# A change to a kernel

A Trainium2 kernel in raw Bass. Each change is traced through the code before it is run; then its result is given, and at the end why.

## The inputs

The reference program's inputs, by name, type and shape:

~~~text
L0_attn_x: float32 [4, 2048, 256]
L0_attn_weight_qkv: float32 [256, 768]
L0_attn_out_w: float32 [256, 256]
L0_attn_out_b: float32 [256]
L0_ffn_W_r: float32 [256, 256]
L0_ffn_W_k: float32 [256, 256]
L0_ffn_W_v: float32 [256, 256]
L0_ffn_mu_r: float32 [256]
L0_ffn_mu_k: float32 [256]
~~~

## The kernel

This version passes the check below. Parts that the changes do not touch are left out, as marked.

~~~python
from contextlib import ExitStack
import concourse.bass as bass
from concourse import mybir
F32 = mybir.dt.float32
F32R = mybir.dt.float32r
F16 = mybir.dt.float16
ALU = mybir.AluOpType
ACT = mybir.ActivationFunctionType
P = 128
BLK = 512
EPS = 1e-5
def sandwich(nc, x, w_qkv, out_w, out_b, w_r, w_k, w_v, mu_r, mu_k, out):
    NB, N, D = x.shape
    LOW = D // 4
    HALVES = D // P
    NJ = N // BLK
    NT = BLK // P
    NC = N // BLK
    NKT = N // P
# ... lines 20 to 25 left out
    xb = x.rearrange("b (j t p) d -> b j p t d", p=P, t=NT)
    ob = out.rearrange("b (j t p) d -> b j p t d", p=P, t=NT)
    ctx = ExitStack()
    with ctx:
# ... lines 30 to 35 left out
        ident = sb("ident", [P, P])
        QK, OUT, KEY, REC, VAL = range(5)
        wt_hi = sb("wt_hi", [P, 5, HALVES, D], F32R)
        wt_lo = sb("wt_lo", [P, 5, HALVES, D], F32R)
        w_half = sb("w_half", [P, 3 * D], F16)
        bias_row = sb("bias_row", [P, D])
        mu = sb("mu", [P, 2, HALVES])
        one_minus_mu = sb("one_minus_mu", [P, 2, HALVES])
        minus_half = sb("minus_half", [P, NT])
        eps = sb("eps", [P, NT])
        zeros = sb("zeros", [P, NT])
# ... lines 47 to 59 left out
        probs = sb("probs", [P, NT, N])
# ... lines 61 to 69 left out
        x_res = sb("x_res", [P, NT, D])
        res = sb("res", [P, NT, D])
        att = sb("att", [P, NT, D])
        gate = sb("gate", [P, NT, D])
        st = sb("st", [P, NT, 6])
        mv = sb("mv", [P, NT, 2])
        var_eps = sb("var_eps", [P, NT])
        rstd = sb("rstd", [P, NT])
        minus_mean = sb("minus_mean", [P, NT])
        shift = sb("shift", [P, NT])
        gst = sb("gst", [P, NT, 6])
        gmv = sb("gmv", [P, NT, 2])
        gvar_eps = sb("gvar_eps", [P, NT])
        grstd = sb("grstd", [P, NT])
        gminus_mean = sb("gminus_mean", [P, NT])
        gshift = sb("gshift", [P, NT])
        xt = sb("xt", [P, HALVES, BLK + 1])
        tmp = sb("tmp", [P, 2, HALVES, BLK])
        mixed = sb("mixed", [P, 2, HALVES, BLK])
        xm_hi = sb("xm_hi", [P, 2, HALVES, BLK], F32R)
        xm_lo = sb("xm_lo", [P, 2, HALVES, BLK], F32R)
        yk_hi = sb("yk_hi", [P, HALVES, BLK], F32R)
        yk_lo = sb("yk_lo", [P, HALVES, BLK], F32R)
        S = [bank(f"S{i}") for i in range(4)]
        T = S
        Y = [bank(f"Y{i}") for i in range(HALVES)]
        M = [bank(f"M{i}") for i in range(2)]
        def f32(ap):
            return ap.bitcast(F32)
        def pair(ap):
            return ap.rearrange("p (t d) -> p t d", t=2)
# ... lines 101 to 114 left out
        pv_done = sem("pv_done"); y_hi_made = sem("y_hi_made"); y_lo_made = sem("y_lo_made")
        sum_made = sem("sum_made"); inv_made = sem("inv_made"); o_done = sem("o_done"); att_made = sem("att_made")
        res_in = sem("res_in"); stored = sem("stored")
        stats = sem("stats"); moments = sem("moments"); eps_added = sem("eps_added"); mean_turned = sem("mean_turned")
        rstd_made = sem("rstd_made"); shift_made = sem("shift_made")
        att_normed = sem("att_normed"); res_made = sem("res_made"); mix_in_made = sem("mix_in_made")
        mix_in_turned = sem("mix_in_turned"); xt_made = sem("xt_made"); carried = sem("carried")
        prev_part = sem("prev_part"); mixed_made = sem("mixed_made"); xm_hi_made = sem("xm_hi_made")
        xm_lo_made = sem("xm_lo_made")
        key_done = sem("key_done"); relu_made = sem("relu_made"); sq_made = sem("sq_made"); sq_hi_made = sem("sq_hi_made")
        sq_lo_made = sem("sq_lo_made")
        rec_done = sem("rec_done"); rec_exp = sem("rec_exp"); rec_plus = sem("rec_plus"); rec_made = sem("rec_made")
        val_done = sem("val_done"); gated_made = sem("gated_made")
        g_stats = sem("g_stats"); g_moments = sem("g_moments"); g_eps_added = sem("g_eps_added")
        g_mean_turned = sem("g_mean_turned"); g_rstd_made = sem("g_rstd_made"); g_shift_made = sem("g_shift_made")
        g_normed = sem("g_normed"); out_made = sem("out_made")
        waited = sem("waited")
        EXPS = NT + 1
        stage_qkv = [probs[:, 0, h * 3 * D:(h + 1) * 3 * D] for h in range(HALVES)]
        stage_w = probs[:, 1, :].rearrange("p (w h c) -> p w h c", w=4, h=HALVES)
        STAGED = (out_w, w_k, w_r, w_v)
# ... lines 136 to 141 stand in the diff
            def load_x(b, i):
                n = x_in[i]
                sp.dma_start(xin[:, i, :, 0:LOW], xb[b, i, :, :, D - LOW:D]).then_inc(n, 16)
# ... lines 145 to 153 stand in the diff
            sp.dma_start(stage_qkv[0][LOW:P, :], w_qkv[0:LOW, :]).then_inc(qkv_in, 16)
            sp.dma_start(stage_qkv[1], w_qkv[LOW:D - LOW, :]).then_inc(qkv_in, 16)
            load_x(0, 0)
            load_x(0, 1)
            for i, w in enumerate(STAGED):
                sp.dma_start(stage_w[:, i], w.rearrange("(h p) c -> p h c", p=P)).then_inc(w_in, 16)
            for i in range(2, NJ):
                load_x(0, i)
            sp.dma_start(bias_row[:, :], out_b.rearrange("(a n) -> a n", a=1).broadcast_to([P, D])).then_inc(vec_in, 16)
            for i, m in enumerate((mu_r, mu_k)):
                for h in range(HALVES):
                    sp.dma_start(mu[:, i, h:h + 1], m[h * P:(h + 1) * P].rearrange("(p a) -> p a", a=1)).then_inc(vec_in, 16)
            sp.dma_start(x_res[:, :, :], xb[0, 0]).then_inc(res_in, 16)
            with sp.Fori(0, NB - 1) as b:
                sp.wait_ge(x_turned, (b + 1) * NJ)
                sp.wait_ge(v_lo_made, (b + 1) * NJ)
                for i in range(NJ):
                    load_x(b + 1, i)
                with sp.Fori(0, NJ - 1) as j:
                    block_io(b * NJ + j, (b, j), (b, j + 1))
# ... lines 174 to 181 stand in the diff
            pool.memset(minus_half[:, :], -0.5).then_inc(consts_made, 1)
            pool.memset(eps[:, :], EPS).then_inc(consts_made, 1)
            pool.memset(zeros[:, :], 0.0).then_inc(consts_made, 1)
            pool.wait_ge(ident_zero, 1)
            pool.affine_select(out=ident[:, :], in_=ident[:, :], compare_op=ALU.not_equal, fill=1.0, base=0,
                               pattern=[[-1, P]], channel_multiplier=1).then_inc(ident_made, 1)
            pool.wait_ge(consts_made, 3)
            def rsqrt(p, i):
                n = p * 2 + i
                pool.wait_ge(moments, (n + 1) * NT)
                pool.tensor_tensor(var_eps[:, :], mv[:, :, 1], eps[:, :], ALU.add).then_inc(eps_added, 1)
                if i == 0:
                    pool.tensor_tensor(minus_mean[:, :], zeros[:, :], mv[:, :, 0], ALU.subtract).then_inc(mean_turned, 1)
                pool.wait_ge(eps_added, n + 1)
                pool.tensor_tensor(rstd[:, :], var_eps[:, :], minus_half[:, :], ALU.pow).then_inc(rstd_made, 1)
                if i == 0:
                    pool.wait_ge(rstd_made, n + 1)
                    pool.wait_ge(mean_turned, p + 1)
                    pool.tensor_tensor(shift[:, :], minus_mean[:, :], rstd[:, :], ALU.mult).then_inc(shift_made, 1)
            def gate_rsqrt(p):
                pool.wait_ge(g_moments, (p + 1) * NT)
                pool.tensor_tensor(gvar_eps[:, :], gmv[:, :, 1], eps[:, :], ALU.add).then_inc(g_eps_added, 1)
                pool.tensor_tensor(gminus_mean[:, :], zeros[:, :], gmv[:, :, 0], ALU.subtract).then_inc(g_mean_turned, 1)
                pool.wait_ge(g_eps_added, p + 1)
                pool.tensor_tensor(grstd[:, :], gvar_eps[:, :], minus_half[:, :], ALU.pow).then_inc(g_rstd_made, 1)
                pool.wait_ge(g_rstd_made, p + 1)
                pool.wait_ge(g_mean_turned, p + 1)
                pool.tensor_tensor(gshift[:, :], gminus_mean[:, :], grstd[:, :], ALU.mult).then_inc(g_shift_made, 1)
            def pre_rsqrt(n, i):
                pool.wait_ge(pre_moments, (n + 1) * NT)
                pool.tensor_tensor(pvar_eps[:, i, :], pmv[:, i, :, 1], eps[:, :], ALU.add).then_inc(pre_eps, 1)
                pool.wait_ge(pre_eps, n + 1)
                pool.tensor_tensor(prstd[:, i, :], pvar_eps[:, i, :], minus_half[:, :], ALU.pow).then_inc(pre_rstd, 1)
            def split_low(p, i):
                for h in range(HALVES):
                    pool.wait_ge(xm_hi_made, p * 4 + 2 * i + h + 1)
                    pool.tensor_tensor(xm_lo[:, i, h, :], mixed[:, i, h, :], f32(xm_hi[:, i, h, :]),
                                       ALU.subtract).then_inc(xm_lo_made, 1)
            def values_low(b, blocks):
                for i in blocks:
                    tiles = slice(i * NT, (i + 1) * NT)
# ... lines 223 to 225 left out
            def finish(p):
                gate_rsqrt(p)
                for t in range(NT):
                    pool.wait_ge(g_normed, p * NT + t + 1)
                    pool.tensor_tensor(gate[:, t, :], gate[:, t, :], res[:, t, :], ALU.add).then_inc(out_made, 1)
# ... lines 231 to 237 left out
            def score_stage(g, post, older, first):
                if older:
                    finish(g - 2)
                if first is not None:
                    values_low(first, range(0, NJ // 2))
                if post:
                    add_attention(g - 1)
                if first is not None:
                    values_low(first, range(NJ // 2, NJ))
            def carry(p, next_first):
                if next_first:
                    pool.memset(xt[:, :, 0:1], 0.0).then_inc(carried, 1)
                else:
                    pool.tensor_copy(xt[:, :, 0:1], xt[:, :, BLK:BLK + 1]).then_inc(carried, 1)
            def value_stage(g, post, next_x, next_first):
                p = g - 1
                if next_x is not None:
                    pre_rsqrt(next_x[0] * NJ + next_x[1], next_x[1])
                if post:
                    split_low(p, 0)
                if next_x is not None:
                    pre_rsqrt(next_x[0] * NJ + next_x[1] + 1, next_x[1] + 1)
                if post:
                    split_low(p, 1)
                    carry(p, next_first)
                    for m in range(HALVES):
                        pool.wait_ge(sq_made, p * 2 + m + 1)
                        pool.wait_ge(sq_hi_made, p * 2 + m + 1)
                        pool.tensor_tensor(yk_lo[:, m, :], mixed[:, 1, m, :], f32(yk_hi[:, m, :]),
                                           ALU.subtract).then_inc(sq_lo_made, 1)
            for i in range(NJ):
                pre_rsqrt(i, i)
            pool.memset(xt[:, :, 0:1], 0.0).then_inc(carried, 1)
            score_stage(0, False, False, 0)
            value_stage(0, False, None, False)
            score_stage(1, True, False, None)
            value_stage(1, True, None, False)
            with pool.Fori(0, NB - 1) as b:
                for j in range(2, NJ):
                    score_stage(b * NJ + j, True, True, None)
                    value_stage(b * NJ + j, True, (b + 1, (j - 2) * XPER), False)
                score_stage(b * NJ + NJ, True, True, b + 1)
                value_stage(b * NJ + NJ, True, None, True)
                score_stage(b * NJ + NJ + 1, True, True, None)
                value_stage(b * NJ + NJ + 1, True, None, False)
# ... lines 283 to 291 stand in the diff
                return act.activation(out_, in_, ACT.Copy)
            def round_low(n, i, again=True):
                act.wait_ge(pre_normed, (n + 1) * NT)
                if again:
                    act.wait_ge(xn_made, n)
                copy(x_half[:, :, :], xin[:, i, :, 0:P]).then_inc(x_half_made, 1)
                act.wait_ge(x_half_made, n + 1)
                copy(xin[:, i, :, 0:P], x_half[:, :, :]).then_inc(xn_made, 1)
            def x_out_low(n, i, banks):
                act.wait_ge(x_turned, n + 1)
                copy(xt_low[:, i * BLK:(i + 1) * BLK], banks[0][:, :]).then_inc(xt_low_made, 1)
            def x_out_high(i, banks):
                copy(xt_hi[:, i * BLK:(i + 1) * BLK], banks[1][:, :]).then_inc(xt_hi_made, 1)
            def x_out(n, i, banks):
                x_out_low(n, i, banks)
                x_out_high(i, banks)
            def query_out(g, m, banks):
                act.wait_ge(q_done, g * HALVES + m + 1)
                copy(q_hi[:, m, :], banks[m][:, :]).then_inc(q_hi_made, 1)
# ... lines 311 to 313 left out
            def attention_out(p):
                act.wait_ge(pv_done, (p + 1) * NKT)
                for m in range(HALVES):
                    copy(yk_hi[:, m, :], Y[m][:, :]).then_inc(y_hi_made, 1)
# ... lines 318 to 327 left out
            def gate_norm(p):
                act.wait_ge(g_shift_made, p + 1)
                for t in range(NT):
                    act.activation(gate[:, t, :], gate[:, t, :], ACT.Identity, bias=gshift[:, t:t + 1],
                                   scale=grstd[:, t:t + 1]).then_inc(g_normed, 1)
            def attention_norm(p):
                act.wait_ge(shift_made, p + 1)
                for t in range(NT):
                    act.activation(att[:, t, :], att[:, t, :], ACT.Identity, bias=shift[:, t:t + 1],
                                   scale=rstd[:, t:t + 1]).then_inc(att_normed, 1)
            def before(p, i):
                for h in range(HALVES):
                    act.wait_ge(xt_made, p * 2 + h + 1)
                    act.activation(tmp[:, i, h, :], xt[:, h, 0:BLK], ACT.Copy,
                                   scale=one_minus_mu[:, i, h:h + 1]).then_inc(prev_part, 1)
            def split_high(p, i):
                for h in range(HALVES):
                    act.wait_ge(mixed_made, p * 4 + 2 * i + h + 1)
                    copy(xm_hi[:, i, h, :], mixed[:, i, h, :]).then_inc(xm_hi_made, 1)
            def mix_in_out(p):
                act.wait_ge(carried, p + 1)
                for h in range(HALVES):
                    act.wait_ge(mix_in_turned, p * 2 + h + 1)
                    copy(xt[:, h, 1:BLK + 1], M[h][:, :]).then_inc(xt_made, 1)
            def relu(p):
                act.wait_ge(mixed_made, p * 4 + 4)
                for m in range(HALVES):
                    act.wait_ge(key_done, p * 2 + m + 1)
                    act.activation(tmp[:, 1, m, :], M[m][:, :], ACT.Relu).then_inc(relu_made, 1)
            def squares(p):
                act.wait_ge(xm_lo_made, p * 4 + 4)
                for m in range(HALVES):
                    act.wait_ge(relu_made, p * 2 + m + 1)
                    act.activation(mixed[:, 1, m, :], tmp[:, 1, m, :], ACT.Square).then_inc(sq_made, 1)
                    act.activation(yk_hi[:, m, :], tmp[:, 1, m, :], ACT.Square).then_inc(sq_hi_made, 1)
            def receptance(p):
                for i in range(2):
                    act.wait_ge(rec_done, p * 2 + i + 1)
                    act.activation(tmp[:, 0, i, :], M[i][:, :], ACT.Exp, scale=-1.0).then_inc(rec_exp, 1)
            def score_stage(g, post, older, first):
                if post and first is None:
                    attention_out(g - 1)
                if first is not None:
                    x_out(first * NJ + 2, 2, Y)
                    x_out(first * NJ + 3, 3, M)
                if older:
                    gate_norm(g - 2)
                if first is not None:
                    for i in range(NJ):
                        copy(v_hi[:, i * NT:(i + 1) * NT, :], xin[:, i, :, :]).then_inc(v_hi_made, 1)
                for t in range(NT - 1):
                    if post and t == 1:
                        attention_norm(g - 1)
                    row_exp(g, t)
                softmax_exp(g, NT - 1, slice(0, BLK), part_sum[:, 0:1])
# ... lines 383 to 423 left out
            copy(w_half[:, :], stage_qkv[0]).then_inc(w_half_made, 1)
            act.wait_ge(w_half_made, 1)
            copy(stage_qkv[0], w_half[:, :]).then_inc(w_rounded, 1)
            def weight_turned(i):
                act.wait_ge(w_turned, i + 1)
                copy(turned_w[:, i], pair(W_BANKS[i][:, :])).then_inc(w_copied, 1)
            def weight_high(w, bank):
                copy(wt_hi[:, w], pair(bank[:, :])).then_inc(w_hi_made, 1)
# ... lines 432 to 448 left out
            score_stage(0, False, False, 0)
            value_stage(0, False, None, True)
            score_stage(1, True, False, None)
            act.wait_ge(mu_made, 1)
            value_stage(1, True, None, True)
            with act.Fori(0, NB - 1) as b:
                for j in range(2, NJ):
                    score_stage(b * NJ + j, True, True, None)
                    value_stage(b * NJ + j, True, (b + 1, (j - 2) * XPER), j + 1 < NJ, b + 1 if j + 1 == NJ else None)
                next_batch(b + 1)
                score_stage(b * NJ + NJ, True, True, b + 1)
                value_stage(b * NJ + NJ, True, None, True)
                score_stage(b * NJ + NJ + 1, True, True, None)
                value_stage(b * NJ + NJ + 1, True, None, True)
# ... lines 463 to 481 stand in the diff
                return dve.tensor_tensor(out_lo, psum, f32(hi), ALU.subtract)
            def pre_stat(b, i):
                dve.wait_ge(x_in[i], (b + 1) * 48)
                for t in range(NT):
                    dve.bn_stats(pst[:, i, t, :], xin[:, i, t, :]).then_inc(pre_stats, 1)
                dve.wait_ge(pre_stats, (b * NJ + i + 1) * NT)
                dve.sem_inc(waited, 1)
                for t in range(NT):
                    dve.bn_aggr(pmv[:, i, t, :], pst[:, i, t, :]).then_inc(pre_moments, 1)
            def pre_norm(b, i):
                dve.wait_ge(pre_rstd, b * NJ + i + 1)
                for t in range(NT):
                    o = xin[:, i, t, :]
                    dve.tensor_scalar(o, o, pmv[:, i, t, 0:1], prstd[:, i, t:t + 1],
                                      ALU.subtract, ALU.mult).then_inc(pre_normed, 1)
            def x_low(n, i, banks):
                cols = slice(i * BLK, (i + 1) * BLK)
                dve.wait_ge(xt_hi_made, n + 1)
                low_part(xt_lo[:, cols], banks[1][:, :], xt_hi[:, cols]).then_inc(xt_lo_made, 1)
            def queries_low(g, banks):
                for m in range(HALVES):
                    dve.wait_ge(q_hi_made, g * HALVES + m + 1)
                    low_part(q_lo[:, m, :], banks[m][:, :], q_hi[:, m, :]).then_inc(q_lo_made, 1)
# ... lines 505 to 518 left out
            def attention_low(p):
                for m in range(HALVES):
                    dve.wait_ge(y_hi_made, p * 2 + m + 1)
                    low_part(yk_lo[:, m, :], Y[m][:, :], yk_hi[:, m, :]).then_inc(y_lo_made, 1)
# ... lines 523 to 528 left out
            def attention(p, t):
                dve.wait_ge(o_done, p * 2 + t // 2 + 1)
                dve.wait_ge(inv_made, p + 1)
                dve.scalar_tensor_tensor(out=att[:, t, :], in0=M[t // 2][:, (t % 2) * D:(t % 2 + 1) * D],
                                         scalar=inv_sum[:, t:t + 1], in1=bias_row[:, :],
                                         op0=ALU.mult, op1=ALU.add).then_inc(att_made, 1)
            def tile_moments(p, i):
                dve.wait_ge(stats, (p * 2 + i + 1) * NT)
                dve.sem_inc(waited, 1)
                for t in range(NT):
                    dve.bn_aggr(mv[:, t, :], st[:, t, :]).then_inc(moments, 1)
            def attention_stat(p, t):
                dve.wait_ge(att_made, p * NT + t + 1)
                dve.bn_stats(st[:, t, :], att[:, t, :]).then_inc(stats, 1)
            def res_stat(p, t):
                dve.wait_ge(res_made, p * NT + t + 1)
                dve.bn_stats(st[:, t, :], res[:, t, :]).then_inc(stats, 1)
            def mix_in(p):
                dve.wait_ge(rstd_made, p * 2 + 2)
                for t in range(NT):
                    dve.tensor_scalar(att[:, t, :], res[:, t, :], mv[:, t, 0:1], rstd[:, t:t + 1],
                                      ALU.subtract, ALU.mult).then_inc(mix_in_made, 1)
            def mixes(p, i):
                for h in range(HALVES):
                    dve.wait_ge(prev_part, p * 4 + 2 * i + h + 1)
                    dve.scalar_tensor_tensor(out=mixed[:, i, h, :], in0=xt[:, h, 1:BLK + 1], scalar=mu[:, i, h:h + 1],
                                             in1=tmp[:, i, h, :], op0=ALU.mult, op1=ALU.add).then_inc(mixed_made, 1)
            def one_plus(p):
                for i in range(2):
                    dve.wait_ge(rec_exp, p * 2 + i + 1)
                    dve.tensor_scalar(tmp[:, 0, i, :], tmp[:, 0, i, :], 1.0, None, ALU.add).then_inc(rec_plus, 1)
            def sigmoid(p, t):
                i, cols = t // 2, slice((t % 2) * D, (t % 2 + 1) * D)
                dve.wait_ge(rec_plus, p * 2 + i + 1)
                dve.reciprocal(tmp[:, 0, i, cols], tmp[:, 0, i, cols]).then_inc(rec_made, 1)
            def gated(p, older):
                for i in range(2):
                    dve.wait_ge(val_done, p * 2 + i + 1)
                    dve.wait_ge(rec_made, p * NT + 2 * i + 2)
                    if older:
                        dve.wait_ge(stored, p * 16)
                    dve.tensor_tensor(gate[:, 2 * i:2 * i + 2, :], pair(M[i][:, :]), pair(tmp[:, 0, i, :]),
                                      ALU.mult).then_inc(gated_made, 1)
            def gated_stats(p):
                for t in range(NT):
                    dve.wait_ge(gated_made, p * 2 + t // 2 + 1)
                    dve.bn_stats(gst[:, t, :], gate[:, t, :]).then_inc(g_stats, 1)
                dve.wait_ge(g_stats, (p + 1) * NT)
                dve.sem_inc(waited, 1)
                for t in range(NT):
                    dve.bn_aggr(gmv[:, t, :], gst[:, t, :]).then_inc(g_moments, 1)
# ... lines 580 to 615 left out
            def value_stage(g, post, older, next_x, next_query, next_b=None):
# ... lines 617 to 645 left out
            def weight_low(i):
                w, src = ((QK, QK_BANK), *zip((KEY, REC, VAL), W_BANKS[4:]), (OUT, OUT_BANK))[i]
                dve.wait_ge(w_hi_made, i + 1)
                low_part(wt_lo[:, w], pair(src[:, :]), wt_hi[:, w]).then_inc(w_lo_made, 1)
# ... lines 650 to 665 left out
            dve.tensor_scalar(one_minus_mu[:, :, :], mu[:, :, :], -1.0, 1.0, ALU.mult, ALU.add).then_inc(mu_made, 1)
            score_stage(0, False, False, 0)
            value_stage(0, False, False, None, True)
            score_stage(1, True, False, None)
            value_stage(1, True, False, None, True)
            with dve.Fori(0, NB - 1) as b:
                for j in range(2, NJ):
                    score_stage(b * NJ + j, True, True, None)
                    value_stage(b * NJ + j, True, True, (b + 1, (j - 2) * XPER), j + 1 < NJ,
                                b + 1 if j + 1 == NJ else None)
                next_batch(b + 1)
                score_stage(b * NJ + NJ, True, True, b + 1)
                value_stage(b * NJ + NJ, True, True, None, True)
                score_stage(b * NJ + NJ + 1, True, True, None)
                value_stage(b * NJ + NJ + 1, True, True, None, True)
# ... lines 681 to 705 stand in the diff
                pe.matmul(out_, a_hi, b_hi, start=start, stop=False)
                pe.matmul(out_, a_hi, b_lo, start=False, stop=False)
                return pe.matmul(out_, a_lo, b_hi, start=False, stop=stop)
            def two(out_, a_hi, a_lo, b, start, stop):
                pe.matmul(out_, a_hi, b, start=start, stop=False)
                return pe.matmul(out_, a_lo, b, start=False, stop=stop)
            def turn_x(n, i, banks):
                pe.wait_ge(xn_made, n + 1)
                for t in range(NT):
                    for band in range(HALVES):
                        mm = pe.transpose(banks[band][:, t * P:(t + 1) * P],
                                          xin[:, i, t, band * P:(band + 1) * P], ident[:, :])
                mm.then_inc(x_turned, 1)
            def queries(j, banks):
                tokens = bass.ds(j * BLK, BLK)
                for m in range(HALVES):
                    cols = slice(m * P, (m + 1) * P)
# ... lines 723 to 725 left out
            def next_batch(b):
                pe.wait_ge(xt_low_made, b * NJ + 1)
                pe.wait_ge(xt_lo_made, b * NJ + 1)
                pe.wait_ge(gated_made, (b * NJ - 1) * 2)
                queries(0, M)
                turn_x(b * NJ + 1, 1, S[2:])
            def scores(g, u):
# ... lines 733 to 735 left out
                rows, cols = slice(t * P, (t + 1) * P), slice(c * BLK, (c + 1) * BLK)
# ... lines 737 to 739 left out
            def turn_probs(g, kt):
# ... lines 741 to 744 left out
                for t in range(NT):
                    mm = pe.transpose(T[kt % 4][:, t * P:(t + 1) * P], probs[:, t, kt * P:(kt + 1) * P], ident[:, :])
                mm.then_inc(p_turned, 1)
            def by_rows(a_hi, a_lo, w, done):
                for t in range(NT):
                    rows = slice(t * P, (t + 1) * P)
                    for h in range(HALVES):
                        mm = three(M[t // 2][:, (t % 2) * D:(t % 2 + 1) * D], a_hi[:, h, rows], a_lo[:, h, rows],
# ... lines 753 to 755 left out
            def project_out(p):
                pe.wait_ge(y_lo_made, p * 2 + 2)
                by_rows(yk_hi, yk_lo, OUT, o_done)
            def turn_mix_in(p):
                pe.wait_ge(mix_in_made, p * NT + NT)
                for h in range(HALVES):
                    for t in range(NT):
                        mm = pe.transpose(M[h][:, t * P:(t + 1) * P], att[:, t, h * P:(h + 1) * P], ident[:, :])
                    mm.then_inc(mix_in_turned, 1)
            def mix_keys(p):
                pe.wait_ge(xm_lo_made, p * 4 + 4)
                pe.wait_ge(rec_exp, p * 2 + 2)
                for m in range(HALVES):
                    cols = slice(m * P, (m + 1) * P)
                    for h in range(HALVES):
                        mm = three(M[m][:, :], wt_hi[:, KEY, h, cols], wt_lo[:, KEY, h, cols], xm_hi[:, 1, h, :],
                                   xm_lo[:, 1, h, :], h == 0, h == HALVES - 1)
                    mm.then_inc(key_done, 1)
            def receptance(p):
                pe.wait_ge(xm_lo_made, p * 4 + 2)
                by_rows(xm_hi[:, 0], xm_lo[:, 0], REC, rec_done)
            def mix_values(p):
                pe.wait_ge(sq_lo_made, p * 2 + 2)
                by_rows(yk_hi, yk_lo, VAL, val_done)
            def score_stage(g, post, first, next_query, next_b=None):
                p = g - 1
                pe.wait_ge(q_lo_made, (g + 1) * HALVES)
                for u in range(UNITS):
                    if first is not None and 1 <= u < NC:
                        pe.wait_ge(xt_low_made, first * NJ + u + 1)
                        pe.wait_ge(xt_lo_made, first * NJ + u + 1)
                    scores(g, u)
                    if first is not None:
                        if u == 0:
                            if post:
                                pe.wait_ge(y_lo_made, p * 2 + 2)
                            turn_x(first * NJ + 2, 2, Y)
                        if u == 1:
                            turn_x(first * NJ + 3, 3, M)
                    if post and u == (2 if first is None else 3):
                        project_out(p)
                if next_query is not None:
                    queries(next_query, M)
                if next_b is not None:
                    turn_x(next_b * NJ, 0, M)
            def value_stage(g, post, first, next_query, next_b=None):
# ... lines 802 to 834 left out
            def turn_weight(i):
                for h in range(HALVES):
                    for e in range(HALVES):
                        mm = pe.transpose(W_BANKS[i][:, h * D + e * P:h * D + (e + 1) * P],
                                          sources[i][e][:, h * P:(h + 1) * P], ident[:, :])
                mm.then_inc(w_turned, 1)
            def multiply_weights(a, b, to):
                pe.wait_ge(w_copied, b + 1)
                for e in range(HALVES):
                    for h in range(HALVES):
                        mm = pe.matmul(to[:, e * D:(e + 1) * D], turned_w[:, a, h, e * P:(e + 1) * P],
                                       turned_w[:, b, h, :], start=h == 0, stop=h == HALVES - 1)
                mm.then_inc(w_multiplied, 1)
# ... lines 848 to 862 left out
            value_stage(0, False, 0, 1)
            score_stage(1, True, None, 2)
            value_stage(1, True, None, 2)
            with pe.Fori(0, NB - 1) as b:
                for j in range(2, NJ):
                    following = j + 1 if j + 1 < NJ else None
                    next_b = b + 1 if following is None else None
                    score_stage(b * NJ + j, True, None, following, next_b)
                    value_stage(b * NJ + j, True, None, following, next_b)
                next_batch(b + 1)
                score_stage(b * NJ + NJ, True, b + 1, 1)
                value_stage(b * NJ + NJ, True, b + 1, 1)
                score_stage(b * NJ + NJ + 1, True, None, 2)
                value_stage(b * NJ + NJ + 1, True, None, 2)
            for j in range(2, NJ):
# ... lines 878 to 889 stand in the diff
    import numpy as np
    import concourse.bacc as bacc
    from concourse.bass_utils import run_bass_kernel_spmd
    nc = bacc.Bacc("TRN2", target_bir_lowering=False, num_devices=1)
    arrays, args = {}, []
    for name in _INS:
        a = np.ascontiguousarray(inputs[name])
        arrays[f"in_{name}"] = a
        args.append(nc.dram_tensor(f"in_{name}", a.shape, mybir.dt.from_np(a.dtype), kind="ExternalInput").ap())
    shape = arrays["in_L0_attn_x"].shape
    out = nc.dram_tensor("out_x", shape, F32, kind="ExternalOutput").ap()
    sandwich(nc, *args, out)
    r = run_bass_kernel_spmd(nc, [arrays], core_ids=[0])
    return r.results[0]["out_x"]
~~~

## The check

Each version is built for the chip and then run in the instruction-level simulator with its race detector on. The run must end, and the outputs must be finite and agree with the reference within bounds. A version can fail by a data race, a semaphore race, a deadlock, NaN or inf, wrong values, a read of memory that it has not written, or a refusal by the build. The simulator fills memory that was never written with NaN and refuses most reads of bytes that still belong to an earlier tile. The race detector takes semaphore waits and drains, with what follows from them, as order. Queue order serves between TensorE's matmuls and transposes, except in the row-tile case below; on another engine it does not order a compute instruction's write after an earlier compute instruction's read, whatever the distance. It also counts as data races, when nothing orders them, two engines on one PSUM bank and 32-partition quadrant, reads included; two matmuls from different row tiles of one tiling mode into one bank and quadrant; and two Pool instructions in which different Q7 cores both read or both write the same 16 partitions, the cores being counted from each operand's start partition. A wait on an engine's compute instruction covers its earlier compute instructions. Most reads of SBUF or PSUM bytes last written under another tensor's name are refused, padding included.

## Change 1, to the kernel above

~~~diff
--- before.py
+++ after.py
@@ -136,6 +136,14 @@
         turned_w = probs[:, 2, :].rearrange("p (w h c) -> p w h c", w=4, h=HALVES)
         W_BANKS = S + M + Y[:1]
         QK_BANK, OUT_BANK = Y[1], S[2]
+        last = NB * NJ - 1
+        PT = NT // 2
+        last_res = probs[:, 2, 0:NT * D].rearrange("p (t d) -> p t d", t=NT)
+        last_rec = probs[:, 3, 0:2 * BLK].rearrange("p (i c) -> p i c", i=2)
+        def half_tiles(a):
+            return range(a * PT, (a + 1) * PT)
+        def half_cols(a):
+            return slice(a * PT * P, (a + 1) * PT * P)
         block = ctx.enter_context(nc.Block())
         @block.sync
         def _(sp):
@@ -145,9 +153,8 @@
                 sp.dma_start(xin[:, i, :, LOW:2 * LOW], xb[b, i, :, :, 0:LOW]).then_inc(n, 16)
                 sp.dma_start(xin[:, i, :, 2 * LOW:D], xb[b, i, :, :, LOW:D - LOW]).then_inc(n, 16)
             def block_io(g, at, following):
-                if following is not None:
-                    sp.wait_ge(res_made, (g + 1) * NT)
-                    sp.dma_start(x_res[:, :, :], xb[following]).then_inc(res_in, 16)
+                sp.wait_ge(res_made, (g + 1) * NT)
+                sp.dma_start(x_res[:, :, :], xb[following]).then_inc(res_in, 16)
                 sp.wait_ge(out_made, (g + 1) * NT)
                 sp.dma_start(ob[at], gate[:, :, :]).then_inc(stored, 16)
             sp.dma_start(stage_qkv[0][0:LOW, :], w_qkv[D - LOW:D, :]).then_inc(qkv_in, 16)
@@ -174,8 +181,11 @@
                 block_io(b * NJ + NJ - 1, (b, NJ - 1), (b + 1, 0))
             with sp.Fori(0, NJ - 1) as j:
                 block_io((NB - 1) * NJ + j, (NB - 1, j), (NB - 1, j + 1))
-            block_io(NB * NJ - 1, (NB - 1, NJ - 1), None)
-            sp.wait_ge(stored, NB * NJ * 16)
+            for a in range(2):
+                tiles = slice(a * PT, (a + 1) * PT)
+                sp.wait_ge(out_made, last * NT + (a + 1) * PT)
+                sp.dma_start(ob[NB - 1, NJ - 1][:, tiles, :], gate[:, tiles, :]).then_inc(stored, 16)
+            sp.wait_ge(stored, (NB * NJ + 1) * 16)
         @block.gpsimd
         def _(pool):
             pool.memset(ident[:, :], 0.0).then_inc(ident_zero, 1)
@@ -283,9 +293,51 @@
             for g in range((NB - 1) * NJ + 2, NB * NJ):
                 score_stage(g, True, True, None)
                 value_stage(g, True, None, False)
-            score_stage(NB * NJ, True, True, None)
-            value_stage(NB * NJ, True, None, True)
-            finish(NB * NJ - 1)
+            def half_rsqrt(i, a):
+                n = last * 2 + 2 * i + a + 1
+                t = slice(a * PT, (a + 1) * PT)
+                pool.wait_ge(moments, (last * 2 + i) * NT + (a + 1) * PT)
+                pool.tensor_tensor(var_eps[:, t], mv[:, t, 1], eps[:, t], ALU.add).then_inc(eps_added, 1)
+                if i == 0:
+                    pool.tensor_tensor(minus_mean[:, t], zeros[:, t], mv[:, t, 0], ALU.subtract).then_inc(mean_turned, 1)
+                pool.wait_ge(eps_added, n)
+                pool.tensor_tensor(rstd[:, t], var_eps[:, t], minus_half[:, t], ALU.pow).then_inc(rstd_made, 1)
+                if i == 0:
+                    pool.wait_ge(rstd_made, n)
+                    pool.wait_ge(mean_turned, last + a + 1)
+                    pool.tensor_tensor(shift[:, t], minus_mean[:, t], rstd[:, t], ALU.mult).then_inc(shift_made, 1)
+            def half_gate_rsqrt(a):
+                n = last + a + 1
+                t = slice(a * PT, (a + 1) * PT)
+                pool.wait_ge(g_moments, last * NT + (a + 1) * PT)
+                pool.tensor_tensor(gvar_eps[:, t], gmv[:, t, 1], eps[:, t], ALU.add).then_inc(g_eps_added, 1)
+                pool.tensor_tensor(gminus_mean[:, t], zeros[:, t], gmv[:, t, 0], ALU.subtract).then_inc(g_mean_turned, 1)
+                pool.wait_ge(g_eps_added, n)
+                pool.tensor_tensor(grstd[:, t], gvar_eps[:, t], minus_half[:, t], ALU.pow).then_inc(g_rstd_made, 1)
+                pool.wait_ge(g_rstd_made, n)
+                pool.wait_ge(g_mean_turned, n)
+                pool.tensor_tensor(gshift[:, t], gminus_mean[:, t], grstd[:, t], ALU.mult).then_inc(g_shift_made, 1)
+            for a in range(2):
+                half_rsqrt(0, a)
+            finish(last - 1)
+            for a in range(2):
+                half_rsqrt(1, a)
+            for a in range(2):
+                c = half_cols(a)
+                for place, i in enumerate((1, 0)):
+                    for h in range(HALVES):
+                        pool.wait_ge(xm_hi_made, last * 4 + a * 4 + place * 2 + h + 1)
+                        pool.tensor_tensor(xm_lo[:, i, h, c], mixed[:, i, h, c], f32(xm_hi[:, i, h, c]),
+                                           ALU.subtract).then_inc(xm_lo_made, 1)
+            for a in range(2):
+                c = half_cols(a)
+                for m in range(HALVES):
+                    pool.wait_ge(sq_made, last * 2 + a * 2 + m + 1)
+                    pool.wait_ge(sq_hi_made, last * 2 + a * 2 + m + 1)
+                    pool.tensor_tensor(yk_lo[:, m, c], mixed[:, 1, m, c], f32(yk_hi[:, m, c]),
+                                       ALU.subtract).then_inc(sq_lo_made, 1)
+            for a in range(2):
+                half_gate_rsqrt(a)
         @block.scalar
         def _(act):
             def copy(out_, in_):
@@ -463,19 +515,59 @@
             for g in range((NB - 1) * NJ + 2, NB * NJ):
                 score_stage(g, True, True, None)
                 value_stage(g, True, None, g + 1 < NB * NJ)
-            last = NB * NJ - 1
-            attention_out(last)
+            act.wait_ge(pv_done, (last + 1) * NKT)
+            for a in range(2):
+                c = half_cols(a)
+                for m in range(HALVES):
+                    copy(yk_hi[:, m, c], Y[m][:, c]).then_inc(y_hi_made, 1)
+            for a in range(2):
+                act.wait_ge(shift_made, last + a + 1)
+                for t in half_tiles(a):
+                    act.activation(att[:, t, :], att[:, t, :], ACT.Identity, bias=shift[:, t:t + 1],
+                                   scale=rstd[:, t:t + 1]).then_inc(att_normed, 1)
             gate_norm(last - 1)
-            attention_norm(last)
-            mix_in_out(last)
-            before(last, 0)
-            before(last, 1)
-            split_high(last, 0)
-            split_high(last, 1)
-            receptance(last)
-            relu(last)
-            squares(last)
-            gate_norm(last)
+            def half_mix_in_out(a):
+                start = a * PT * P
+                act.wait_ge(mix_in_turned, last * 2 + a + 1)
+                for h in range(HALVES):
+                    copy(xt[:, h, 1 + start:1 + start + PT * P], Y[h][:, half_cols(a)]).then_inc(xt_made, 1)
+                for i in (1, 0):
+                    for h in range(HALVES):
+                        act.wait_ge(xt_made, last * 2 + a * 2 + h + 1)
+                        act.activation(tmp[:, i, h, half_cols(a)], xt[:, h, start:start + PT * P], ACT.Copy,
+                                       scale=one_minus_mu[:, i, h:h + 1]).then_inc(prev_part, 1)
+            def half_split_high(a, place):
+                c, i = half_cols(a), (1, 0)[place]
+                for h in range(HALVES):
+                    n = last * 4 + a * 4 + place * 2 + h + 1
+                    act.wait_ge(mixed_made, n)
+                    copy(xm_hi[:, i, h, c], mixed[:, i, h, c]).then_inc(xm_hi_made, 1)
+            def half_squares(a):
+                c = half_cols(a)
+                act.wait_ge(key_done, last * 2 + a + 1)
+                for m in range(HALVES):
+                    act.activation(tmp[:, 1, m, c], S[m][:, c], ACT.Relu).then_inc(relu_made, 1)
+                act.wait_ge(xm_lo_made, last * 4 + a * 4 + 2)
+                for m in range(HALVES):
+                    act.wait_ge(relu_made, last * 2 + a * 2 + m + 1)
+                    act.activation(mixed[:, 1, m, c], tmp[:, 1, m, c], ACT.Square).then_inc(sq_made, 1)
+                    act.activation(yk_hi[:, m, c], tmp[:, 1, m, c], ACT.Square).then_inc(sq_hi_made, 1)
+            act.wait_ge(carried, last + 1)
+            half_mix_in_out(0)
+            half_split_high(0, 0)
+            half_split_high(0, 1)
+            half_mix_in_out(1)
+            half_split_high(1, 0)
+            half_split_high(1, 1)
+            for a in range(2):
+                half_squares(a)
+                act.wait_ge(rec_done, last * 2 + a + 1)
+                act.activation(last_rec[:, a, :], S[2 + a][:, :], ACT.Exp, scale=-1.0).then_inc(rec_exp, 1)
+            for a in range(2):
+                act.wait_ge(g_shift_made, last + a + 1)
+                for t in half_tiles(a):
+                    act.activation(gate[:, t, :], gate[:, t, :], ACT.Identity, bias=gshift[:, t:t + 1],
+                                   scale=grstd[:, t:t + 1]).then_inc(g_normed, 1)
         @block.vector
         def _(dve):
             def low_part(out_lo, psum, hi):
@@ -681,25 +773,67 @@
             for g in range((NB - 1) * NJ + 2, NB * NJ):
                 score_stage(g, True, True, None)
                 value_stage(g, True, True, None, g + 1 < NB * NJ)
-            last = NB * NJ - 1
-            attention_low(last)
+            def half_moments(i, a):
+                dve.wait_ge(stats, (last * 2 + i) * NT + (a + 1) * PT)
+                dve.sem_inc(waited, 1)
+                for t in half_tiles(a):
+                    dve.bn_aggr(mv[:, t, :], st[:, t, :]).then_inc(moments, 1)
+            for a in range(2):
+                c = half_cols(a)
+                for m in range(HALVES):
+                    dve.wait_ge(y_hi_made, last * 2 + a * 2 + m + 1)
+                    low_part(yk_lo[:, m, c], Y[m][:, c], yk_hi[:, m, c]).then_inc(y_lo_made, 1)
             inverse_sums(last)
+            for a in range(2):
+                for t in half_tiles(a):
+                    attention(last, t)
+                for t in half_tiles(a):
+                    attention_stat(last, t)
+                half_moments(0, a)
             gated_stats(last - 1)
+            dve.wait_ge(res_in, (last + 1) * 16)
+            for a in range(2):
+                for t in half_tiles(a):
+                    dve.wait_ge(att_normed, last * NT + t + 1)
+                    dve.tensor_tensor(last_res[:, t, :], x_res[:, t, :], att[:, t, :], ALU.add).then_inc(res_made, 1)
+                for t in half_tiles(a):
+                    dve.wait_ge(res_made, last * NT + t + 1)
+                    dve.bn_stats(st[:, t, :], last_res[:, t, :]).then_inc(stats, 1)
+                half_moments(1, a)
+            for a in range(2):
+                dve.wait_ge(rstd_made, last * 2 + 2 + a + 1)
+                for t in half_tiles(a):
+                    dve.tensor_scalar(att[:, t, :], last_res[:, t, :], mv[:, t, 0:1], rstd[:, t:t + 1],
+                                      ALU.subtract, ALU.mult).then_inc(mix_in_made, 1)
+            for a in range(2):
+                start = a * PT * P
+                for place, i in enumerate((1, 0)):
+                    for h in range(HALVES):
+                        dve.wait_ge(prev_part, last * 4 + a * 4 + place * 2 + h + 1)
+                        dve.scalar_tensor_tensor(out=mixed[:, i, h, half_cols(a)], in0=xt[:, h, 1 + start:1 + start + PT * P],
+                                                 scalar=mu[:, i, h:h + 1], in1=tmp[:, i, h, half_cols(a)],
+                                                 op0=ALU.mult, op1=ALU.add).then_inc(mixed_made, 1)
+            for a in range(2):
+                dve.wait_ge(rec_exp, last * 2 + a + 1)
+                dve.tensor_scalar(last_rec[:, a, :], last_rec[:, a, :], 1.0, None, ALU.add).then_inc(rec_plus, 1)
+                dve.wait_ge(rec_plus, last * 2 + a + 1)
+                dve.reciprocal(last_rec[:, a, :], last_rec[:, a, :]).then_inc(rec_made, PT)
+            dve.wait_ge(stored, last * 16)
+            for a in range(2):
+                dve.wait_ge(val_done, last * 2 + a + 1)
+                dve.wait_ge(rec_made, last * NT + (a + 1) * PT)
+                dve.tensor_tensor(gate[:, a * PT:(a + 1) * PT, :], pair(M[a][:, :]), pair(last_rec[:, a, :]),
+                                  ALU.mult).then_inc(gated_made, 1)
+                dve.wait_ge(gated_made, last * 2 + a + 1)
+                for t in half_tiles(a):
+                    dve.bn_stats(gst[:, t, :], gate[:, t, :]).then_inc(g_stats, 1)
+                dve.wait_ge(g_stats, last * NT + (a + 1) * PT)
+                dve.sem_inc(waited, 1)
+                for t in half_tiles(a):
+                    dve.bn_aggr(gmv[:, t, :], gst[:, t, :]).then_inc(g_moments, 1)
             for t in range(NT):
-                attention(last, t)
-                attention_stat(last, t)
-            tile_moments(last, 0)
-            for t in range(NT):
-                res_stat(last, t)
-            tile_moments(last, 1)
-            mix_in(last)
-            mixes(last, 0)
-            mixes(last, 1)
-            one_plus(last)
-            for t in range(NT):
-                sigmoid(last, t)
-            gated(last, True)
-            gated_stats(last)
+                dve.wait_ge(g_normed, last * NT + t + 1)
+                dve.tensor_tensor(gate[:, t, :], gate[:, t, :], last_res[:, t, :], ALU.add).then_inc(out_made, 1)
         @block.tensor
         def _(pe):
             def three(out_, a_hi, a_lo, b_hi, b_lo, start, stop):
@@ -878,12 +1012,36 @@
                 following = j + 1 if j + 1 < NJ else None
                 score_stage((NB - 1) * NJ + j, True, None, following)
                 value_stage((NB - 1) * NJ + j, True, None, following)
-            last = NB * NJ - 1
-            project_out(last)
-            turn_mix_in(last)
-            receptance(last)
-            mix_keys(last)
-            mix_values(last)
+            def half_rows(a, to, a_hi, a_lo, w, done):
+                for t in half_tiles(a):
+                    rows, cols = slice(t * P, (t + 1) * P), slice((t % PT) * D, (t % PT + 1) * D)
+                    for h in range(HALVES):
+                        mm = three(to[:, cols], a_hi[:, h, rows], a_lo[:, h, rows], wt_hi[:, w, h, :], wt_lo[:, w, h, :],
+                                   h == 0, h == HALVES - 1)
+                mm.then_inc(done, 1)
+            for a in range(2):
+                pe.wait_ge(y_lo_made, last * 2 + (a + 1) * 2)
+                half_rows(a, M[a], yk_hi, yk_lo, OUT, o_done)
+            for a in range(2):
+                pe.wait_ge(mix_in_made, last * NT + (a + 1) * PT)
+                for h in range(HALVES):
+                    for t in half_tiles(a):
+                        mm = pe.transpose(Y[h][:, t * P:(t + 1) * P], att[:, t, h * P:(h + 1) * P], ident[:, :])
+                mm.then_inc(mix_in_turned, 1)
+            for a in range(2):
+                c = half_cols(a)
+                pe.wait_ge(xm_lo_made, last * 4 + a * 4 + 2)
+                for m in range(HALVES):
+                    cols = slice(m * P, (m + 1) * P)
+                    for h in range(HALVES):
+                        mm = three(S[m][:, c], wt_hi[:, KEY, h, cols], wt_lo[:, KEY, h, cols], xm_hi[:, 1, h, c],
+                                   xm_lo[:, 1, h, c], h == 0, h == HALVES - 1)
+                mm.then_inc(key_done, 1)
+                pe.wait_ge(xm_lo_made, last * 4 + a * 4 + 4)
+                half_rows(a, S[2 + a], xm_hi[:, 0], xm_lo[:, 0], REC, rec_done)
+            for a in range(2):
+                pe.wait_ge(sq_lo_made, last * 2 + (a + 1) * 2)
+                half_rows(a, M[a], yk_hi, yk_lo, VAL, val_done)
 _INS = ["L0_attn_x", "L0_attn_weight_qkv", "L0_attn_out_w", "L0_attn_out_b", "L0_ffn_W_r", "L0_ffn_W_k",
         "L0_ffn_W_v", "L0_ffn_mu_r", "L0_ffn_mu_k"]
 def kernel(**inputs):
~~~

### Trace

**Step 1. The diff by hunk.**
- Setup: `last`, `PT = NT // 2 = 2`. New views are `last_res` (probs tile row 2) and `last_rec` (probs tile row 3). `half_tiles` and `half_cols` give tiles 0..1 or 2..3, columns 0:256 or 256:512.
- sync: `block_io` loses its None case. The last block is stored in two halves on `stored`, with final count (NB*NJ+1)*16.
- gpsimd: the last post stage becomes half-sized rsqrt, `xm_lo` and `yk_lo` work. `add_attention(last)`, the last `carry` and `finish(last)` go.
- scalar: half copies of Y into `yk_hi`; half norms; half copies of Y into `xt`; half Relu from S[0], S[1]; Exp from S[2], S[3] into `last_rec`.
- vector: half `low_part` from Y, residual into `last_res`, half moments, mixes, sigmoid and gate, and the final add.
- tensor: half projections to M[a], transposes to Y[h], keys to S[m], receptance to S[2+a], values to M[a].

**Step 2. sync counts.** The loops run `block_io` for blocks 0 to last-1, giving last*16 on `stored`; two half stores add 32. last = NB*NJ-1, so the total is (NB*NJ+1)*16, equal to the wait. Half a waits `out_made` at last*NT + 2 or +4, and DVE increments it once per tile in order. The vector engine's `dve.wait_ge(stored, last*16)` precedes the first new write of `gate`, so the store of block last-1 has landed. The counts agree.

**Step 3. probs as scratch.** Does PE still read probs when `last_res` is written? ACT waits `pv_done` at (last+1)*NKT before the first `y_hi_made`. DVE waits on that count, and the PV products for each kt follow the transposes of probs on the in-order PE queue. `last_res` is written later still. `last_rec` is written by ACT itself, after its `pv_done` wait. DVE writes `last_res` before `bn_stats` reads it, through `res_made`; the 1024-column width lies in a row that holds N columns. No stale read appears here.

**Step 4. Pool counts and possible deadlock.** `carried` starts at 1 and gains one for each p from 0 to last-1, so it reaches last+1, which is ACT's wait. Pool's order is rsqrt(0,0), rsqrt(0,1), `finish(last - 1)`, then rsqrt(1,a). `finish` needs `g_normed` from ACT's `gate_norm(last - 1)`, which sits behind the two attention norms. These need only `shift_made`, already given. `finish` also needs `g_moments` from `gated_stats(last - 1)`, which DVE issues after both `half_moments(0, a)`; those wait on nothing from `finish`. For half a of i=0, `eps_added` is last*2+a+1; for i=1 it is last*2+2+a+1. These match the increments. No cycle among these.

**Step 5. First Y use.** ACT issues, with only the one `pv_done` wait before all four:
`copy(yk_hi[:, m, c], Y[m][:, c]).then_inc(y_hi_made, 1)`
in the order Y[0] 0:256 (count base+1, base = last*2), Y[1] 0:256 (+2), Y[0] 256:512 (+3), Y[1] 256:512 (+4).
DVE's first trip is `dve.wait_ge(y_hi_made, last * 2 + a * 2 + m + 1)`, base+1, then `low_part(yk_lo[:, m, c], Y[m][:, c], ...)`, reading Y[0] 0:256.

Is DVE's read of Y[0] ordered with ACT's third copy, which also reads Y[0]? The wait at base+1 covers only the first copy. ACT waits neither on `y_lo_made` nor on anything else between its second and third copies. Nothing orders the pair. Y[0] is a name out of eight banks, S 4 + Y 2 + M 2, each indexed to 512 fp32 columns, or 2048 bytes: one full bank. Both operands cover all 128 partitions, hence all four quadrants. The Trainium skill's PSUM page states that two different engines on one bank and quadrant collide even as two reads and even at disjoint columns. The check counts that as a data race. The second trip repeats it: the read of Y[1] 0:256 after base+2 against ACT's fourth copy of Y[1]. In the old order, ACT copied Y[0] whole then Y[1] whole, so DVE's reading of Y[0] met only Y[1] traffic; the split by halves removed that separation.

**Step 6. Second Y use.** PE's a=0 transposes fill Y[0] and Y[1] columns 0:256, then increment `mix_in_turned`. The a=1 trip waits only `pe.wait_ge(mix_in_made, last * NT + 4)` and writes columns 256:512. ACT's `half_mix_in_out(0)` reads Y[h] 0:256 after `mix_in_turned` base+1. `mix_in_made` comes from DVE's second pair of `tensor_scalar`, which waits on `rstd_made` from Pool, not on `xt_made`. So the PE write and the ACT read of the same bank are also unordered.

**Step 7. Key banks.** After key half 0 and receptance half 0, PE waits `xm_lo_made` at last*4+6 and writes S[0], S[1] columns 256:512. ACT's Relu of half 0 reads S[0], S[1] columns 0:256 after `key_done`. `xm_lo` for half 1 depends on `half_split_high(1, 0)`, which precedes `half_squares(0)` on ACT. Thus no path runs from the Relu to the PE write: a third collision of the same kind. Accumulation itself is sound: half 1's `start` clears bits after half 0's group has ended.

**Step 8. M and S[2+a].** Projection half 1 writes M[1] while DVE reads M[0], which are different banks. Value half 0 writes M[0] after `sq_lo_made`, whose chain passes through att, the mix and the keys, after DVE's reads of both M banks. Receptance half 1 goes to S[3] while ACT reads S[2]. These use separate banks and close.

**Step 9. Legality.** The new Pool operands, among them `mv`, `rstd`, `mixed`, `xm_*` and `yk_*`, are all SBUF. VectorE takes one PSUM input in each of `low_part`, `attention` and the gate multiply. Halves of 256 columns lie within one bank. Nothing points to a build refusal.

**Step 10. Forecast.** No deadlock, count error or unwritten read was found on the printed lines. The fault met first is the unordered pair on Y[0] (step 5): ACT copying columns 256:512 while DVE may read 0:256. No wait orders it on any schedule, and the Y transposes and S keys repeat the pattern. The expected failure is a PSUM bank conflict reported as a data race.

Verdict before the run: it fails with a data race (chance of passing: 4 in 100).

### Result

The version failed with a data race.

~~~text
PsumBankConflict: PSUM bank conflict (core 0): DVE READ(Y0) and the earlier Activation READ(Y0) both use PSUM bank 4, partitions 0-31, and nothing orders them: the earlier instruction is Activation instruction #878 and engine DVE is only synchronized with Activation instructions through #876.
Prior Instruction I-2043 : ACT Activation out=[dt.float32r@yk_hi_set+256:[[1024, 128], [1, 256]]] in=[dt.float32@Y0_set+256:[[512, 128], [1, 256]], 0, 1, 0] func=ActivationFunctionType.Copy  update:S[y_hi_made]++1
Current Instruction I-3844 : DVE TensorTensor wait:S[y_hi_made]>=31 out=[dt.float32r@yk_lo_set:[[1024, 128], [1, 256]]] in=[dt.float32@Y0_set:[[512, 128], [1, 256]], dt.float32@yk_hi_set:[[1024, 128], [1, 256]]] op=AluOpType.subtract  update:S[y_lo_made]++1
~~~

## Trying a fix

Step 5 found it. DVE's wait for y_hi_made>=31 is last * 2 + 1 and reaches Activation #876; the earlier read is #878, ACT's third copy, Y[0] columns 256:512. DVE must wait until ACT has left each bank. Steps 6 and 7 need one bank per half.

~~~diff
--- before.py
+++ after.py
@@ -531,5 +531,5 @@
                 act.wait_ge(mix_in_turned, last * 2 + a + 1)
                 for h in range(HALVES):
-                    copy(xt[:, h, 1 + start:1 + start + PT * P], Y[h][:, half_cols(a)]).then_inc(xt_made, 1)
+                    copy(xt[:, h, 1 + start:1 + start + PT * P], Y[a][:, half_cols(h)]).then_inc(xt_made, 1)
                 for i in (1, 0):
                     for h in range(HALVES):
@@ -547,5 +547,5 @@
                 act.wait_ge(key_done, last * 2 + a + 1)
                 for m in range(HALVES):
-                    act.activation(tmp[:, 1, m, c], S[m][:, c], ACT.Relu).then_inc(relu_made, 1)
+                    act.activation(tmp[:, 1, m, c], S[a][:, half_cols(m)], ACT.Relu).then_inc(relu_made, 1)
                 act.wait_ge(xm_lo_made, last * 4 + a * 4 + 2)
                 for m in range(HALVES):
@@ -782,5 +782,5 @@
                 c = half_cols(a)
                 for m in range(HALVES):
-                    dve.wait_ge(y_hi_made, last * 2 + a * 2 + m + 1)
+                    dve.wait_ge(y_hi_made, last * 2 + HALVES + m + 1)
                     low_part(yk_lo[:, m, c], Y[m][:, c], yk_hi[:, m, c]).then_inc(y_lo_made, 1)
             inverse_sums(last)
@@ -1027,5 +1027,6 @@
                 for h in range(HALVES):
                     for t in half_tiles(a):
-                        mm = pe.transpose(Y[h][:, t * P:(t + 1) * P], att[:, t, h * P:(h + 1) * P], ident[:, :])
+                        at = (h * PT + t % PT) * P
+                        mm = pe.transpose(Y[a][:, at:at + P], att[:, t, h * P:(h + 1) * P], ident[:, :])
                 mm.then_inc(mix_in_turned, 1)
             for a in range(2):
@@ -1035,5 +1036,5 @@
                     cols = slice(m * P, (m + 1) * P)
                     for h in range(HALVES):
-                        mm = three(S[m][:, c], wt_hi[:, KEY, h, cols], wt_lo[:, KEY, h, cols], xm_hi[:, 1, h, c],
+                        mm = three(S[a][:, half_cols(m)], wt_hi[:, KEY, h, cols], wt_lo[:, KEY, h, cols], xm_hi[:, 1, h, c],
                                    xm_lo[:, 1, h, c], h == 0, h == HALVES - 1)
                 mm.then_inc(key_done, 1)
~~~

The waits for base+3 and base+4 cover ACT's last first-use read of Y[0] and Y[1]. Transposes and keys of half a now fill Y[a] and S[a], while ACT reads the other half's bank. Producer and consumer index the same columns, and each key group ends before the next one starts in its bank. Counts stay unchanged and no wait cycle appears. The remaining risk is a hidden fault in the many other new half-sized stages or in left-out lines. Chance of passing: 86 in 100.

The patched version passed the check.

The run confirms that the patched version passes the whole check; it was not run on a chip. The patch cures all three conflicts: DVE's subtracts now follow ACT's reads of their bank, and transposes and keys use one bank per half. It gives up overlapping DVE's first-half subtracts with ACT's second-half copy of the same bank. The Y transpose and S key hunks were never tested alone.

## Why change 1 failed

The rule is in the check and the message: two engines on one PSUM bank and quadrant need an order, reads included. Before the change, `attention_out` copied each Y bank whole before its increment, and `attention_low` waited for that count, so ACT's next copy touched only the other bank.

A chip is exposed too. The Trainium skill's PSUM page measured ScalarE-read with VectorE-read on one bank and quadrant raising `PSUM_COLLISION`, disjoint columns included, with mostly wrong data for colliding readers. It needs the accesses to overlap in time; not run here.

The trace in hindsight. The forecast was right. Step 5 decided it, naming the very pair that the message reports.

The second pair of step 5, on Y[1], is cured by the same changed wait. Steps 6 and 7 named two further conflicts. The first run stopped before settling either, and no run tested them alone. The patched version has neither, because half a uses only `Y[a]` for the transposes and only `S[a]` for the keys.

Step 3 relied on left-out lines for where the PV products and their `pv_done` increments stand; the pass fits it.

To carry over. When a stage is split into column halves to overlap engines, list for each PSUM bank which engine touches it in each half; if both halves share a bank and a 32-partition quadrant, a count covering only the first half leaves the other engine's second-half access unordered unless something else orders it, and that is a conflict even between two reads of disjoint columns.
